# A change to a kernel

A Trainium2 kernel in raw Bass. Each change is traced through the code before it is run; then its result is given, and at the end why.

## The inputs

From the reference program:

~~~python
kernel_name = 'mk_early_fusion_embed_d1_tok_img1024_r4_794f15'
~~~

The reference program's inputs, by name, type and shape:

~~~text
x: float32 [16, 3, 96, 96]
x_txt: int32 [16, 32]
L0_tok_W: float32 [256, 768]
L0_tok_b: float32 [256]
L0_txt_weight_l: float32 [32000, 128]
L0_txt_weight_r: float32 [128, 256]
L0_attn_W_q: float32 [256, 1024]
L0_attn_W_k: float32 [256, 1024]
L0_attn_W_v: float32 [256, 1024]
L0_attn_W_gate: float32 [256, 1024]
L0_attn_b_gate: float32 [1024]
L0_attn_W_o: float32 [1024, 256]
L0_ffn_Wg: float32 [256, 8]
L0_ffn_W1: float32 [8, 256, 512]
L0_ffn_b1: float32 [8, 512]
L0_ffn_W2: float32 [8, 512, 256]
L0_ffn_b2: float32 [8, 256]
~~~

## The kernel

This version passes the check below. Parts that the changes do not touch are left out, as marked.

~~~python
from contextlib import ExitStack
import numpy as np
import concourse.bass as bass
from concourse import mybir
F32 = mybir.dt.float32
F32R = mybir.dt.float32r
I32 = mybir.dt.int32
U32 = mybir.dt.uint32
ALU = mybir.AluOpType
ACT = mybir.ActivationFunctionType
AX_X = mybir.AxisListType.X
P = 128
B, NP, NT = 16, 36, 32
T = NP + NT
TOK = B * T
D, PD = 256, 768
KE = 128
VOCAB = 32000
H, DK = 16, 64
HP = H // 2
E, FH = 8, 512
DC, PC, FC = D // P, PD // P, FH // P
HALF = TOK // 2
GB = 4
G = B // GB
GT = GB * T
# ... lines 27 to 34 left out
RT = -(-TOK // P)
DUP = RT * P - TOK
PICKS = 2
A = PICKS * RT
NB = (PICKS * TOK - E) // P + E
BN = -(-TOK // P)
XQ = -(-HALF // P)
XTAIL = HALF - (XQ - 1) * P
EARLY_W = 3
def build(nc, x_idx, patches, w_tok, b_tok, w_l, w_r, w_attn, w_o, w_gate, w_ffn, b_ffn, out, xrows):
    with ExitStack() as ctx:
# ... lines 46 to 48 left out
        def sb(name, shape, dt=F32, at=None):
            c = cursor if at is None else at
            t = nc.alloc_sbuf_tensor_at(name, shape, dt, offset=c[0])
            c[0] += -(-int(np.prod(shape[1:])) * 4 // 32) * 32
            assert c[0] <= nc.sbuf_usable_end
            return t
        hT = sb("hT", [P, DC, TOK])
# ... lines 56 to 58 left out
        oT = sb("oT", [P, HP, TOK])
        wo = sb("wo", [P, HP, D])
        end_o = cursor[0]
        causal = sb("causal", [P, 2, GT])
        causal_bits = sb("causal_bits", [P, 2, GT], U32)
        first = sb("first", [P, HALF])
        ident = sb("ident", [P, P])
        mean_w = sb("mean_w", [P, P])
        ones = sb("ones", [P, 1])
        eps = sb("eps", [P, 1])
        warm = sb("warm", [P, 1])
        btok = sb("btok", [P, DC])
        u_ok = sb("u_ok", [P, B])
        ok_col = sb("ok_col", [P, 1])
        ok_sum = sb("ok_sum", [1, 1], I32)
        wg = sb("wg", [P, DC, E])
# ... lines 75 to 81 stand in the diff
        row_no = sb("row_no", [P, PICKS, RT])
        ones_e = sb("ones_e", [P, E])
        spare_no = sb("spare_no", [P, 1])
        lgT = sb("lgT", [E, TOK])
        lg = sb("lg", [P, RT, E])
        pr = sb("pr", [P, RT, E])
        top = sb("top", [P, RT, 8])
        topi = sb("topi", [P, RT, 8], U32)
        topf = sb("topf", [P, RT, 8])
        rs = sb("rs", [P, 3, RT])
        idx_i = sb("idx_i", [P, G], I32)
# ... lines 93 to 107 left out
        kU = [sb(f"kU{i}", [P, TOK]) for i in range(2)]
        ln_end = cursor[0]
        qA = [sb(f"qA{i}", [P, TOK]) for i in range(2)]
        vb = [sb(f"vb{i}", [P, B, P]) for i in range(2)]
        pb = [sb(f"pb{i}", [P, 2, GT]) for i in range(2)]
# ... lines 113 to 118 left out
        over = [start_w]
        w1 = sb("w1", [P, E, 2 * WF], at=over)
        assert EARLY_W * 2 * WF * 4 <= start - start_w
        bias = sb("bias", [P, E, FH + D], at=over)
        xrow = sb("xrow", [P, 2, XQ, D], at=over)
        hrow = sb("hrow", [P, 2, XQ, D], at=over)
        cursor[0] = max(cursor[0], over[0])
        over = [start_o]
        share = sb("share", [P, PICKS, RT], at=over)
        share_hi = sb("share_hi", [P, PICKS, RT], F32R, at=over)
        share_lo = sb("share_lo", [P, PICKS, RT], F32R, at=over)
# ... lines 130 to 136 stand in the diff
        pos_i = sb("pos_i", [P, A], I32, at=over)
        place_of = sb("place_of", [P, A], at=over)
        border = sb("border", [P, A], at=over)
        in_block = sb("in_block", [P, A, NB], at=over)
        at_place = sb("at_place", [P, A, P], F32R, at=over)
        entry = sb("entry", [P, A, 3, NB], F32R, at=over)
# ... lines 143 to 145 left out
        gather_u = sb("gather_u", [P, NB], U32, at=over)
        scatter_u = sb("scatter_u", [P, NB], U32, at=over)
# ... lines 148 to 158 left out
        xc = sb("xc", [P, 2, DC, HALF])
        std = sb("std", [P, 2, HALF])
        vT = nc.alloc_sbuf_tensor_at("vT", [P, TOK], F32, offset=at_xc)
        over = [start]
# ... lines 163 to 169 left out
        ps = ctx.enter_context(nc.psum_tensor("ps", [P, 8, 512], F32))
        def slot(k, n=GT):
            return ps[:, 2 * k:2 * k + 2, 0:n]
        def half(t, c, lead=()):
            return t[(slice(None),) + lead + (slice(c * HALF, (c + 1) * HALF),)].rearrange(
                "p (j n) -> p j n", j=2)
        def banks(t):
            return t.rearrange("p (j n) -> p j n", j=2)
        def squares(c):
# ... lines 179 to 184 stand in the diff
        s_const = sem("s_const")
        s_gt_mm, s_gt = sem("s_gt_mm"), sem("s_gt")
        s_patch_mm, s_text_mm, s_emb, s_txt = sem("s_patch_mm"), sem("s_text_mm"), sem("s_emb"), sem("s_txt")
        s_mean, s_xc, s_sq, s_var, s_std = sem("s_mean"), sem("s_xc"), sem("s_sq"), sem("s_var"), sem("s_std")
        s_rstd, s_xn, s_xnhi, s_xnlo = sem("s_rstd"), sem("s_xn"), sem("s_xnhi"), sem("s_xnlo")
# ... lines 190 to 193 left out
        s_vt, s_vmm, s_v, s_pmm, s_p, s_omm, s_o = (sem(n) for n in ("s_vt", "s_vmm", "s_v", "s_pmm", "s_p", "s_omm", "s_o"))
        s_okcol, s_okmm, s_ok, s_way = sem("s_okcol"), sem("s_okmm"), sem("s_ok"), sem("s_way")
        s_womm, s_h2 = sem("s_womm"), sem("s_h2")
        s_rows_mm, s_rows, s_xrows, s_hrows = sem("s_rows_mm"), sem("s_rows"), sem("s_xrows"), sem("s_hrows")
        s_lgmm, s_lgt, s_lgtok, s_prob, s_exps = (sem(n) for n in ("s_lgmm", "s_lgt", "s_lgtok", "s_prob", "s_exps"))
        s_pick, s_count, s_share, s_off, s_place, s_entry, s_tabmm, s_owner, s_tab = (
            sem(n) for n in ("s_pick", "s_count", "s_share", "s_off", "s_place", "s_entry", "s_tabmm", "s_owner", "s_tab"))
# ... lines 201 to 208 left out
        def early(n, count):
            return isinstance(n, int) and n < count
# ... lines 211 to 215 left out
        def _(sp):
# ... lines 217 to 225 left out
            for hp in range(HP):
# ... lines 227 to 229 left out
                if hp == 1:
                    sp.dma_start(wo[:], w_o).then_inc(s_wo, 16)
                    sp.dma_start(wg[:], w_gate).then_inc(s_wg, 16)
# ... lines 233 to 236 left out
            with sp.If(in_range < P):
                with sp.Fori(0, HP) as hp:
# ... lines 239 to 242 left out
            sp.wait_ge(s_o, 4 * HP)
            sp.dma_start(w1[:, EARLY_W:], w_ffn[EARLY_W:].rearrange("e p n -> p e n")).then_inc(s_experts, 16)
            sp.dma_start(bias[:], b_ffn.to_broadcast([P, E * (FH + D)])).then_inc(s_bias, 16)
            def rows(dram, t, c, done):
                at = c * HALF
# ... lines 248 to 255 stand in the diff
            sp.wait_ge(s_xrows, 64)
            sp.wait_ge(s_hrows, 80)
            sp.wait_ge(s_added, 16 * NB)
        def three(pe, outs, pairs):
            for n, dst in enumerate(outs):
                for i, (shi, slo, mhi, mlo) in enumerate(pairs):
# ... lines 262 to 266 left out
        def _(pe):
# ... lines 268 to 277 left out
            def embed_text(c):
                if c == 0:
                    pe.wait_ge(s_const, 5)
                    pe.wait_ge(s_gath, 16 * G)
                    for g in range(G):
                        last = pe.transpose(ps[:, 7, g * P:(g + 1) * P], gath[:, g, :], ident[:])
                    last.then_inc(s_gt_mm, 1)
                    pe.wait_ge(s_gt, 1)
                    pe.wait_ge(s_wr, 32)
                for m in range(DC):
# ... lines 288 to 306 stand in the diff
                                         start=(m == 0), stop=(m == DC - 1))
                last.then_inc(s_var, 1)
            def project(hp, par, mat, c):
                k = proj_slot(hp, mat, c)
                pairs = [(whi[par][:, mat, m, :], wlo[par][:, mat, m, :],
                          [half(xnhi, c, (m,))[:, j, :] for j in range(2)],
                          [half(xnlo, c, (m,))[:, j, :] for j in range(2)]) for m in range(DC)]
                three(pe, [ps[:, 2 * k + j, 0:GT] for j in range(2)], pairs).then_inc(s_proj, 1)
            def first_projections():
# ... lines 316 to 320 left out
                pe.wait_ge(s_std, 2)
# ... lines 322 to 326 left out
            def projections(hp, par):
                pe.wait_ge(s_wlo, hp + 1)
                pe.wait_ge(s_qraw, 2 * hp)
                pe.wait_ge(s_vt, 2 * hp)
# ... lines 331 to 349 left out
            def turn_values(hp, g):
                pe.wait_ge(s_vt, 2 * hp + 1 + g // 2)
                if not (early(hp, 1) and g == 0):
                    pe.wait_ge(s_v, 4 * hp + g)
                for b in range(GB):
# ... lines 355 to 369 stand in the diff
                pe.wait_ge(s_p, 4 * a + g + 1)
                pe.wait_ge(s_v, 4 * a + g + 1)
                if not (early(a, 1) and g == 0):
                    pe.wait_ge(s_o, 4 * a + g)
                for b in range(GB):
                    for h in range(2):
                        last = pe.matmul(ps[DK * h:DK * (h + 1), 7, b * T:(b + 1) * T],
                                         vb[par][0:T, GB * g + b, DK * h:DK * (h + 1)],
                                         pb[g % 2][0:T, h, b * T:(b + 1) * T], start=True, stop=True)
                last.then_inc(s_omm, 1)
            def pair_step(hp, par):
                projections(hp, par)
                for g in range(G):
                    turn_values(hp, g)
                    if g + 1 < G:
                        pair_scores(hp - 1, 1 - par, g + 1)
                    mix(hp - 1, 1 - par, g)
            embed_patches(0)
# ... lines 388 to 397 stand in the diff
            pair_step(1, 1)
            with pe.Fori(2, HP, 2) as i:
                pair_step(i, 0)
                pair_step(i + 1, 1)
# ... lines 402 to 409 stand in the diff
                    pe.wait_ge(s_gdone, hp + 1)
                    for mat in range(MATS):
                        pe.wait_ge(s_gread, 4 * hp + mat + 1)
                        for c in range(2):
                            for j in range(2):
                                for m in range(DC):
                                    w = wraw[0][:, (mat * DC + m) * P:(mat * DC + m + 1) * P]
                                    last = pe.matmul(ps[:, 2 * c + j, 0:GT], w, half(gx, c, (m,))[:, j, :],
                                                     start=(m == 0), stop=(m == DC - 1))
                        last.then_inc(s_gproj, 1)
                    with pe.Fori(0, T) as d:
                        pe.wait_ge(s_gterm, T * hp + d + 1)
                        for c in range(2):
                            for j in range(2):
                                last = pe.matmul(ps[:, 2 * c + j, 0:GT], head_sum[:], half(gprod, c)[:, j, :],
                                                 start=True, stop=True)
                        last.then_inc(s_gbc, 1)
            pe.wait_ge(s_ok, 1)
# ... lines 428 to 452 stand in the diff
                    for m in range(DC):
                        t0 = (0 if src is xc else c * HALF) + q * P
                        cols = src[:, c, m, t0:t0 + w] if src is xc else src[:, m, t0:t0 + w]
# ... lines 456 to 472 stand in the diff
                if not early(b, 2):
                    pe.wait_ge(s_xt, b - 1)
                for m in range(DC):
                    last = pe.transpose(ps[:, 7 * par, m * P:(m + 1) * P], xg[par][:, m * P:(m + 1) * P], ident[:])
# ... lines 477 to 498 left out
            def down(b, par):
                e = expert_of(b)
                pe.wait_ge(s_hr, b + 1)
                if not early(b, 2):
# ... lines 503 to 507 left out
                last.then_inc(s_dn, 1)
            def block_step(b, par):
                up(b + 1, 1 - par)
# ... lines 511 to 536 stand in the diff
                    pe.wait_ge(s_entry, a // RT + 1)
                last = pe.matmul(ps[:, 6, 0:3 * NB], at_place[:, a, :], entry[:, a].rearrange("p v b -> p (v b)"),
                                 start=(a == 0), stop=(a == A - 1))
# ... lines 540 to 545 stand in the diff
            up(1, 1)
            turn_x(2, 0)
            turn_h(0, 0)
# ... lines 549 to 561 left out
        def _(act):
            def embed_patches(c):
                act.wait_ge(s_patch_mm, c + 1)
                for m in range(DC):
                    last = act.activation(
                        hT[:, m, c * HALF:(c + 1) * HALF].rearrange("p (b t) -> p b t", t=T)[:, :, 0:NP],
# ... lines 568 to 581 stand in the diff
            def split_pair(hp, par, wload):
                act.wait_ge(s_wload[par], wload)
                if not early(hp, 2):
                    act.wait_ge(s_proj, 2 * MATS * (hp - 1))
                act.activation(whi[par][:].rearrange("p a b n -> p (a b n)"), wraw[par][:, 0:WA], ACT.Copy)
                act.activation(bneg[par][:], wraw[par][:, WA:WA + 1], ACT.Copy, scale=-1.0).then_inc(s_whi, 1)
            def evacuate_gate(hp, par, c):
# ... lines 589 to 591 left out
                if not early(hp, 1):
# ... lines 593 to 598 left out
                act.activation(u_g[:, tok].rearrange("p (b t) -> p b t", t=T)[:, :, 1:T],
                               e_g[:, tok].rearrange("p (b t) -> p b t", t=T)[:, :, 1:T],
                               ACT.Copy, bias=1.0).then_inc(s_u, 1)
            def evacuate_q(hp, c):
# ... lines 603 to 605 left out
                act.activation(half(qraw, c), slot(proj_slot(hp, QUERY, c)), ACT.Copy).then_inc(s_qraw, 1)
            def evacuate_vt(hp, c):
# ... lines 608 to 610 left out
                act.activation(half(vT, c), slot(proj_slot(hp, VALUE, c)), ACT.Copy).then_inc(s_vt, 1)
            def evacuate_v(hp, par, g):
# ... lines 613 to 615 left out
                act.activation(vb[par][0:T, GB * g:GB * (g + 1), :].rearrange("p b n -> p (b n)"), ps[0:T, 6, :], ACT.Copy).then_inc(s_v, 1)
            def evacuate_o(a, g):
                act.wait_ge(s_omm, 4 * a + g + 1)
                act.activation(oT[:, bass.ds(a, 1), g * GT:(g + 1) * GT], ps[:, 7:8, 0:GT], ACT.Copy).then_inc(s_o, 1)
            def pair_step(hp, par, wload, tail=False):
# ... lines 621 to 633 left out
                for g in range(G):
                    evacuate_v(hp, par, g)
                    evacuate_o(hp - 1, g)
            act.wait_ge(s_const, 4)
            load_table(ACT.Sqrt)
            act.wait_ge(s_wr, 32)
# ... lines 640 to 653 stand in the diff
            split_pair(1, 1, 16)
            evacuate_q(0, 1)
            evacuate_vt(0, 1)
            evacuate_v(0, 0, 0)
            pair_step(1, 1, 32)
            with act.Fori(2, HP - 2, 2) as i:
                pair_step(i, 0, 8 * i + 16)
                pair_step(i + 1, 1, 8 * i + 32)
            pair_step(HP - 2, 0, 16 * (HP // 2))
            pair_step(HP - 1, 1, 0, tail=True)
            for g in range(G):
                evacuate_o(HP - 1, g)
            def general():
                with act.Fori(0, HP) as hp:
                    act.wait_ge(s_gw, 16 * hp + 16)
                    act.wait_ge(s_gdone, hp + 1)
                    act.activation(bneg[0][:], wraw[0][:, WA:WA + 1], ACT.Copy, scale=-1.0).then_inc(s_gset, 1)
# ... lines 671 to 679 left out
            def rows(n, t, c, banks3, tail):
                act.wait_ge(s_rows_mm, n + 1)
                act.activation(t[:, c, 0:4].rearrange("p (a q) d -> p a (q d)", a=2),
                               ps[:, banks3:banks3 + 2, :], ACT.Copy)
                act.activation(t[0:XTAIL, c, 4], ps[0:XTAIL, tail, 0:D], ACT.Copy).then_inc(s_rows, 1)
            def relu(b, par):
                act.wait_ge(s_th, b + 1)
                if not early(b, 2):
                    act.wait_ge(s_dn, b - 1)
                act.activation(hr[par][:], ps[:, 3 + par, :], ACT.Relu).then_inc(s_hr, 1)
            def scale(b, par):
                act.wait_ge(s_yb, b + 1)
                if not early(b, 2):
                    act.wait_ge(s_added, 16 * b - 16)
# ... lines 694 to 714 stand in the diff
            relu(0, 0)
            relu(1, 1)
            scale(0, 0)
# ... lines 718 to 728 left out
        def _(dve):
            links = [0]
            def link(ins):
                links[0] += 1
                ins.then_inc(s_link, 1)
                dve.wait_ge(s_link, links[0])
            dve.wait_ge(s_idx_in, 16)
            link(dve.tensor_copy(idx_f[:], idx_i[:]))
            link(dve.tensor_scalar(idx_n[:], idx_f[:], 0.0, float(VOCAB), ALU.is_lt, ALU.mult))
            link(dve.tensor_tensor(idx_f[:], idx_f[:], idx_n[:], ALU.add))
            dve.tensor_scalar(idx_u[:], idx_f[:], 0.0, float(VOCAB - 1), ALU.max, ALU.min).then_inc(s_idx, 1)
# ... lines 740 to 742 left out
            def embed_text(c):
                dve.wait_ge(s_text_mm, c + 1)
                for m in range(DC):
                    last = dve.tensor_copy(
# ... lines 747 to 773 stand in the diff
            def decay(hp, par):
                for c in range(2):
                    dve.wait_ge(s_u, 2 * hp + c + 1)
                    if not early(hp, 1):
                        dve.wait_ge(s_a, 4 * hp - 2 + 2 * c)
                    dve.tensor_tensor_scan(U[:, c * HALF:(c + 1) * HALF], u_g[:, c * HALF:(c + 1) * HALF], first[:],
                                           1.0, ALU.mult, ALU.add).then_inc(s_scan, 1)
                    dve.wait_ge(s_scan, 2 * hp + c + 1)
                    dve.wait_ge(s_proj, proj_done(hp, KEY, c))
                    if c == 0 and not early(hp, 2):
                        dve.wait_ge(s_pmm, 4 * hp - 4)
                    dve.tensor_tensor(half(kU[par], c), slot(proj_slot(hp, KEY, c)), half(U, c), ALU.mult).then_inc(s_ku, 1)
                dve.wait_ge(s_uok, hp + 1)
                dve.scalar_tensor_tensor(u_ok[:], U[:].rearrange("p (b t) -> p b t", t=T)[:, :, T - 1], U_LIMIT,
                                         u_ok[:], ALU.is_le, ALU.mult).then_inc(s_uok, 1)
            def invert(hp, g):
# ... lines 790 to 800 stand in the diff
                mask(hp - 1, 0)
                for g in range(3):
                    invert(hp, g)
                mask(hp - 1, 1)
                invert(hp, 3)
                mask(hp - 1, 2)
# ... lines 807 to 818 stand in the diff
            decay(0, 0)
            for g in range(G):
                invert(0, g)
            pair_step(1, 1)
            with dve.Fori(2, HP, 2) as i:
                pair_step(i, 0)
                pair_step(i + 1, 1)
            dve.wait_ge(s_uok, HP + 1)
            dve.tensor_reduce(ok_col[:], u_ok[:], AX_X, ALU.min).then_inc(s_okcol, 1)
# ... lines 828 to 834 stand in the diff
                dve.wait_ge(s_qa, 2 * HP)
                dve.tensor_tensor(gx[:], xnhi[:].bitcast(F32), xnlo[:].bitcast(F32), ALU.add)
# ... lines 837 to 841 left out
                def by_batch(t):
                    return t[:].rearrange("p (b t) -> p b t", t=T)
                with dve.Fori(0, HP) as hp:
# ... lines 845 to 854 left out
                    with dve.Fori(0, T, 2) as d:
                        for i in range(2):
                            dve.tensor_tensor(gprod[:], gq[:], gk[i][:], ALU.mult).then_inc(s_gterm, 1)
# ... lines 858 to 862 left out
                            dve.wait_ge(s_gbc, T * hp + d + i + 1)
                            for c in range(2):
                                dve.tensor_tensor(half(gprod, c), slot(c), half(gv[i], c), ALU.mult)
                            dve.drain()
                            dve.tensor_tensor(gsum[:], gsum[:], gprod[:], ALU.add)
                            dve.drain()
                    dve.tensor_copy(oT[:, bass.ds(hp, 1), :], gsum[:].unsqueeze(1))
                    dve.drain().then_inc(s_gdone, 1)
            in_range = dve.value_load(ok_sum[0:1, 0:1], min_val=0, max_val=P)
# ... lines 872 to 891 stand in the diff
            dve.tensor_tensor(lg[:], logits, wide(rs[:, 0, :]), ALU.subtract).then_inc(s_prob, 1)
            dve.wait_ge(s_exps, 1)
            link(dve.tensor_reduce(rs[:, 1, :], pr[:], AX_X, ALU.add))
            link(dve.reciprocal(rs[:, 1, :], rs[:, 1, :]))
            link(dve.tensor_tensor(pr[:], pr[:], wide(rs[:, 1, :]), ALU.mult))
            for r in range(RT):
                last = dve.max(top[:, r, :], pr[:, r, :])
            link(last)
            for r in range(RT):
                last = dve.max_index(topi[:, r, :], top[:, r, :], pr[:, r, :])
            link(last)
# ... lines 903 to 911 stand in the diff
                                   rs[:, 2, :].unsqueeze(1).to_broadcast([P, PICKS, RT]), ALU.mult))
            dve.memset(share[0:DUP, :, RT - 1], 0.0).then_inc(s_share, 1)
            dve.wait_ge(s_share, 2)
            dve.tensor_tensor(share_lo[:], share[:], share_hi[:].bitcast(F32), ALU.subtract).then_inc(s_share, 1)
            flat = "p e a -> p (e a)"
            dve.wait_ge(s_count, 1)
            link(dve.tensor_scalar(total[:], ps[:, 5, 0:A * E].rearrange("p (a e) -> p e a", e=E), float(D), None,
# ... lines 919 to 934 stand in the diff
            link(dve.tensor_scalar(pos_i[:], pos_i[:], P - 1, None, ALU.bitwise_and))
            link(dve.tensor_copy(place_of[:], pos_i[:]))
            link(dve.tensor_tensor(border[:], pos[:], place_of[:], ALU.subtract))
            dve.tensor_tensor(in_block[:], block_start[:].unsqueeze(1).to_broadcast([P, A, NB]),
                              border[:].unsqueeze(2).to_broadcast([P, A, NB]), ALU.is_equal).then_inc(s_off, 1)
            for i in range(PICKS):
                a = slice(i * RT, (i + 1) * RT)
                dve.tensor_tensor(at_place[:, a], place[:].unsqueeze(1).to_broadcast([P, RT, P]),
                                  place_of[:, a].unsqueeze(2).to_broadcast([P, RT, P]), ALU.is_equal
# ... lines 944 to 947 left out
            dve.tensor_scalar(owner_i[:], owner[:], -1.0, None, ALU.add).then_inc(s_owner, 1)
            dve.wait_ge(s_tabmm, 1)
            link(dve.tensor_copy(table[:], ps[:, 6, 0:3 * NB].rearrange("p (v b) -> p v b", b=NB)))
            dve.tensor_scalar(gather_u[:], table[:, 0, :], -1.0, 0.0, ALU.add, ALU.max).then_inc(s_tab, 1)
            link(dve.tensor_scalar(tab[:, 0, :], table[:, 0, :], 0.5, None, ALU.is_lt))
            link(dve.tensor_scalar(tab[:, 0, :], tab[:, 0, :], spare_no[:], -1.0, ALU.mult, ALU.add))
            dve.tensor_tensor(scatter_u[:], table[:, 0, :], tab[:, 0, :], ALU.add).then_inc(s_tab, 1)
            dve.tensor_tensor(shares[:], table[:, 1, :], table[:, 2, :], ALU.add).then_inc(s_tab, 1)
# ... lines 956 to 1001 left out
        def _(pool):
            pool.memset(ident[:], 0.0).then_inc(s_const, 1)
            pool.memset(mean_w[:], 1.0 / D).then_inc(s_const, 1)
            pool.memset(eps[:], LN_EPS).then_inc(s_const, 1)
# ... lines 1006 to 1019 left out
            pool.affine_select(out=keep, in_=keep, compare_op=ALU.is_ge, fill=0.0, base=0,
                               pattern=[[0, 2 * GB], [1, T]], channel_multiplier=-1).then_inc(s_const, 1)
# ... lines 1022 to 1026 left out
            def scale_q(hp, par):
                for c in range(2):
# ... lines 1029 to 1033 left out
                    pool.tensor_tensor(qA[par][:, tok], qraw[:, tok], invU[:, tok], ALU.mult).then_inc(s_qa, 1)
# ... lines 1035 to 1039 left out
            pool.memset(u_g[:].rearrange("p (b t) -> p b t", t=T)[:, :, 0:1], 0.0).then_inc(s_first, 1)
# ... lines 1041 to 1043 left out
            with pool.Fori(2, HP - 2, 2) as i:
                pair_step(i, 0)
                pair_step(i + 1, 1)
            pair_step(HP - 2, 0)
            pair_step(HP - 1, 1, tail=True)
            def iota(t, pattern, base, step=0):
# ... lines 1050 to 1056 stand in the diff
            iota(row_no[:, :, 0:RT - 1], [[0, PICKS], [P, RT - 1]], 1, 1)
            iota(row_no[:, :, RT - 1:RT], [[0, PICKS], [0, 1]], TOK - P + 1, 1)
            iota(spare_no[:], [[0, 1]], TOK + 1, 1)
            pool.memset(ones_e[:], 1.0)
            pool.memset(seg[:], 1.0)
# ... lines 1062 to 1068 stand in the diff
            pool.wait_ge(s_share, 3)
            pool.wait_ge(s_const, 7)
            for i in range(PICKS):
                a = slice(i * RT, (i + 1) * RT)
                for v, t in enumerate((row_no, share_hi, share_lo)):
                    t = t[:, i] if v == 0 else t[:, i].bitcast(F32)
                    last = pool.tensor_tensor(entry[:, a, v, :], in_block[:, a],
                                              t.unsqueeze(2).to_broadcast([P, RT, NB]), ALU.mult)
# ... lines 1077 to 1084 left out
            def scatter(b):
# ... lines 1086 to 1088 left out
                pool.indirect_dma_start(out=out,
                                        out_offset=bass.IndirectOffsetOnAxis(ap=scatter_u[:, b:b + 1], axis=0),
                                        in_=ys[b % 2][:], in_offset=None, bounds_check=TOK + P - 1,
                                        compute_op=ALU.add).then_inc(s_added, 16)
            pool.wait_ge(s_tab, 1)
            pool.wait_ge(s_xrows, 64)
# ... lines 1095 to 1097 left out
            pool.wait_ge(s_hrows, 80)
# ... lines 1099 to 1102 left out
def kernel(x, x_txt, L0_tok_W, L0_tok_b, L0_txt_weight_l, L0_txt_weight_r, L0_attn_W_q, L0_attn_W_k, L0_attn_W_v,
# ... lines 1104 to 1109 left out
    def rows(w, n):
        w = a(w)
        return w.reshape(n, P, w.shape[-1]).transpose(1, 0, 2)
# ... lines 1113 to 1130 left out
    ins = {n: nc.dram_tensor(n, v.shape, mybir.dt.from_np(v.dtype), kind="ExternalInput").ap()
           for n, v in arrays.items()}
    out = nc.dram_tensor("out", (TOK + P, D), F32, kind="ExternalOutput").ap()
    xrows = nc.dram_tensor("xrows", (TOK, D), F32, kind="Internal").ap()
# ... lines 1135 to 1137 left out
~~~

## The check

Each version is built for the chip and then run in the instruction-level simulator with its race detector on. The run must end, and the outputs must be finite and agree with the reference within bounds. A version can fail by a data race, a semaphore race, a deadlock, NaN or inf, wrong values, a read of memory that it has not written, or a refusal by the build. The simulator fills memory that was never written with NaN and refuses most reads of bytes that still belong to an earlier tile. The race detector takes semaphore waits and drains, with what follows from them, as order. Queue order serves between TensorE's matmuls and transposes, except in the row-tile case below; on another engine it does not order a compute instruction's write after an earlier compute instruction's read, whatever the distance. It also counts as data races, when nothing orders them, two engines on one PSUM bank and 32-partition quadrant, reads included; two matmuls from different row tiles of one tiling mode into one bank and quadrant; and two Pool instructions in which different Q7 cores both read or both write the same 16 partitions, the cores being counted from each operand's start partition. A wait on an engine's compute instruction covers its earlier compute instructions. Most reads of SBUF or PSUM bytes last written under another tensor's name are refused, padding included.

## Change 1, to the kernel above

~~~diff
--- before.py
+++ after.py
@@ -75,7 +75,7 @@
         tri = sb("tri", [P, P])
         expert_no = sb("expert_no", [P, PICKS, RT, E])
         seg = sb("seg", [P, E, A])
-        steps = sb("steps", [P, E, BN - 1])
+        steps = sb("steps", [P, E, BN])
         block_start = sb("block_start", [P, NB])
         block_no = sb("block_no", [P, NB, E])
         place = sb("place", [P, P])
@@ -130,7 +130,7 @@
         pick = sb("pick", [P, PICKS, RT, E], at=over)
         total = sb("total", [P, E, A], at=over)
         upto = sb("upto", [P, E, A], at=over)
-        more = sb("more", [P, E, BN - 1], at=over)
+        more = sb("more", [P, E, BN], at=over)
         blocks = sb("blocks", [P, 3, E], at=over)
         pos_e = sb("pos_e", [P, A, E], at=over)
         pos = sb("pos", [P, A], at=over)
@@ -179,6 +179,16 @@
             return oT[:, DC * c:DC * (c + 1), 0:HALF]
         def rstd(c):
             return oT[:, 2 * DC + c, 0:HALF]
+        def squares_of(g):
+            return oT[:, DC * (g % 2):DC * (g % 2 + 1), 0:GT]
+        def rstd_of(g):
+            return oT[:, 2 * DC + g % 2, 0:GT]
+        def centred(g):
+            return xc[:, g // 2, :, (g % 2) * GT:(g % 2 + 1) * GT]
+        def std_of(g):
+            return std[:, g // 2, (g % 2) * GT:(g % 2 + 1) * GT]
+        def group(t, g):
+            return t[:, :, g * GT:(g + 1) * GT]
         s_idx_in, s_idx, s_gath = sem("s_idx_in"), sem("s_idx"), sem("s_gath")
         s_emb_in = [sem(f"s_emb_in{i}") for i in range(EP + 1)]
         s_wr, s_wo, s_wg = sem("s_wr"), sem("s_wo"), sem("s_wg")
@@ -248,8 +258,8 @@
                 sp.dma_start(dram[at:at + (XQ - 1) * P].rearrange("(q p) d -> p q d", p=P), t[:, c, 0:XQ - 1]
                              ).then_inc(done, 16)
                 sp.dma_start(dram[at + (XQ - 1) * P:at + HALF], t[0:XTAIL, c, XQ - 1]).then_inc(done, 16)
-            for n, (dram, t, c, done) in enumerate(((xrows, xrow, 0, s_xrows), (out, hrow, 0, s_hrows),
-                                                    (out, hrow, 1, s_hrows), (xrows, xrow, 1, s_xrows))):
+            for n, (dram, t, c, done) in enumerate(((out, hrow, 0, s_hrows), (out, hrow, 1, s_hrows),
+                                                    (xrows, xrow, 0, s_xrows), (xrows, xrow, 1, s_xrows))):
                 sp.wait_ge(s_rows, n + 1)
                 rows(dram, t, c, done)
             sp.dma_start(out[TOK:TOK + P], hrow[:, 0, 0]).then_inc(s_hrows, 16)
@@ -288,19 +298,16 @@
                     last = pe.matmul(ps[:, 4 * c + 2 + m, 0:HB * NT], wr[:, m * P:(m + 1) * P],
                                      gT[:, c * HB * NT:(c + 1) * HB * NT], start=True, stop=True)
                 last.then_inc(s_text_mm, 1)
-            def mean(k, c):
-                if k == 0:
-                    pe.wait_ge(s_emb, c + 1)
-                    pe.wait_ge(s_txt, c + 1)
-                else:
-                    pe.wait_ge(s_h2, 2 * (c + 1))
+            def mean(c):
+                pe.wait_ge(s_emb, c + 1)
+                pe.wait_ge(s_txt, c + 1)
                 for j in range(2):
                     for m in range(DC):
                         last = pe.matmul(ps[:, 4 * c + j, 0:GT], mean_w[:], half(hT, c, (m,))[:, j, :],
                                          start=(m == 0), stop=(m == DC - 1))
                 last.then_inc(s_mean, 1)
-            def variance(k, c):
-                pe.wait_ge(s_sq, 2 * k + c + 1)
+            def variance(c):
+                pe.wait_ge(s_sq, c + 1)
                 for j in range(2):
                     for m in range(DC):
                         last = pe.matmul(ps[:, 4 * c + j, 0:GT], mean_w[:], banks(squares(c)[:, m, :])[:, j, :],
@@ -355,15 +362,18 @@
                     t = slice((GB * g + b) * T, (GB * g + b + 1) * T)
                     last = pe.transpose(ps[0:T, 6, b * P:(b + 1) * P], vT[:, t], ident[:])
                 last.then_inc(s_vmm, 1)
-            def pair_scores(a, par, g):
+            def pair_scores(a, par, g, bank=4):
                 pe.wait_ge(s_qa, 2 * a + 1 + g // 2)
-                if not (early(a, 1) and g == 0):
+                if early(a, HP) and a == HP - 1 and g:
+                    pe.wait_ge(s_p, 4 * a + g - 1)
+                    pe.wait_ge(s_vt, 2 * HP)
+                elif not (early(a, 1) and g == 0):
                     pe.wait_ge(s_p, 4 * a + g)
                 for h in range(2):
                     rows = slice(DK * h, DK * (h + 1))
                     for b in range(GB):
                         t = slice((GB * g + b) * T, (GB * g + b + 1) * T)
-                        last = pe.matmul(ps[0:T, 4 + h, b * T:(b + 1) * T], kU[par][rows, t], qA[par][rows, t],
+                        last = pe.matmul(ps[0:T, bank + h, b * T:(b + 1) * T], kU[par][rows, t], qA[par][rows, t],
                                          start=True, stop=True)
                 last.then_inc(s_pmm, 1)
             def mix(a, par, g):
@@ -388,10 +398,10 @@
             embed_patches(1)
             embed_text(0)
             embed_text(1)
-            mean(0, 0)
-            mean(0, 1)
-            variance(0, 0)
-            variance(0, 1)
+            mean(0)
+            mean(1)
+            variance(0)
+            variance(1)
             first_projections()
             pe.wait_ge(s_qraw, 2)
             turn_values(0, 0)
@@ -402,8 +412,10 @@
             pe.wait_ge(s_okcol, 1)
             pe.matmul(ps[0:1, 0, 0:1], ok_col[:, 0:1], ones[:, 0:1], start=True, stop=True).then_inc(s_okmm, 1)
             for g in range(G):
-                pair_scores(HP - 1, 1, g)
-                mix(HP - 1, 1, g)
+                pair_scores(HP - 1, 1, g, bank=4 - 2 * (g % 2))
+                if g:
+                    mix(HP - 1, 1, g - 1)
+            mix(HP - 1, 1, G - 1)
             def general():
                 with pe.Fori(0, HP) as hp:
                     pe.wait_ge(s_gw, 16 * hp + 16)
@@ -428,25 +440,59 @@
             in_range = pe.value_load(ok_sum[0:1, 0:1], min_val=0, max_val=P)
             with pe.If(in_range < P):
                 general()
-            def out_projection(c, m, js=(0, 1)):
-                for j in js:
-                    for a in range(HP):
-                        last = pe.matmul(ps[:, 4 * c + 2 * m + j, 0:GT], wo[:, a, m * P:(m + 1) * P],
-                                         half(oT, c, (a,))[:, j, :], start=(a == 0), stop=(a == HP - 1))
-                if js[-1] == 1:
-                    last.then_inc(s_womm, 1)
+            def out_projection(g, m):
+                if g >= 2:
+                    pe.wait_ge(s_h2, 2 * (g - 2) + m + 1)
+                if m == 0 and g >= 1:
+                    pe.wait_ge(s_o, 4 * (HP - 1) + g + 1)
+                for a in range(HP):
+                    last = pe.matmul(ps[:, 2 * (g % 2) + m, 0:GT], wo[:, a, m * P:(m + 1) * P],
+                                     oT[:, a, g * GT:(g + 1) * GT], start=(a == 0), stop=(a == HP - 1))
+                last.then_inc(s_womm, 1)
+            def mean_of(g):
+                pe.wait_ge(s_h2, 2 * (g + 1))
+                if g >= 2:
+                    pe.wait_ge(s_std, 2 + g - 1)
+                for m in range(DC):
+                    last = pe.matmul(ps[:, 4 + g % 2, 0:GT], mean_w[:], group(hT, g)[:, m, :],
+                                     start=(m == 0), stop=(m == DC - 1))
+                last.then_inc(s_mean, 1)
+            def variance_of(g):
+                pe.wait_ge(s_sq, 2 + g + 1)
+                for m in range(DC):
+                    last = pe.matmul(ps[:, 4 + g % 2, 0:GT], mean_w[:], squares_of(g)[:, m, :],
+                                     start=(m == 0), stop=(m == DC - 1))
+                last.then_inc(s_var, 1)
+            def logits(g):
+                pe.wait_ge(s_xn, 2 + g + 1)
+                if g >= 2:
+                    pe.wait_ge(s_lgt, g - 1)
+                for m in range(DC):
+                    last = pe.matmul(ps[0:E, 6 + g % 2, 0:GT], wg[:, m, :], centred(g)[:, m, :],
+                                     start=(m == 0), stop=(m == DC - 1))
+                last.then_inc(s_lgmm, 1)
             pe.wait_ge(s_wo, 16)
-            pe.wait_ge(s_o, 4 * HP - 2)
+            pe.wait_ge(s_wg, 16)
+            pe.wait_ge(s_o, 4 * (HP - 1) + 1)
+            pe.wait_ge(s_p, 4 * HP)
             pe.wait_ge(s_way, 1)
             out_projection(0, 0)
             out_projection(0, 1)
-            pe.wait_ge(s_o, 4 * HP)
-            pe.wait_ge(s_p, 4 * HP)
-            out_projection(1, 0, (0,))
-            mean(1, 0)
-            out_projection(1, 0, (1,))
-            variance(1, 0)
+            out_projection(1, 0)
+            mean_of(0)
             out_projection(1, 1)
+            variance_of(0)
+            out_projection(2, 0)
+            mean_of(1)
+            out_projection(2, 1)
+            variance_of(1)
+            out_projection(3, 0)
+            mean_of(2)
+            logits(0)
+            out_projection(3, 1)
+            variance_of(2)
+            mean_of(3)
+            logits(1)
             def turn_rows(n, src, c, banks3):
                 for q in range(XQ):
                     w = P if q < XQ - 1 else XTAIL
@@ -456,17 +502,11 @@
                         o = (q % 2) * D + m * P
                         last = pe.transpose(ps[0:w, banks3[q // 2], o:o + P], cols, ident[:])
                 last.then_inc(s_rows_mm, 1)
-            def logits(c, bank):
-                for j in range(2):
-                    for m in range(DC):
-                        last = pe.matmul(ps[0:E, bank + j, 0:GT], wg[:, m, :], banks(xc[:, c, m, :])[:, j, :],
-                                         start=(m == 0), stop=(m == DC - 1))
-                last.then_inc(s_lgmm, 1)
             def turn_logits():
-                pe.wait_ge(s_lgt, 2)
+                pe.wait_ge(s_lgt, G)
                 for r in range(RT):
                     t0 = min(r * P, TOK - P)
-                    last = pe.transpose(ps[:, 2, r * E:(r + 1) * E], lgT[:, t0:t0 + P], ident[0:E, 0:E])
+                    last = pe.transpose(ps[:, 4, r * E:(r + 1) * E], lgT[:, t0:t0 + P], ident[0:E, 0:E])
                 last.then_inc(s_lgtok, 1)
             def turn_x(b, par):
                 pe.wait_ge(s_gx[par], 8 * b + 16 - 8 * par)
@@ -511,26 +551,27 @@
                 turn_x(b + 2, par)
                 turn_h(b, par)
                 down(b - 1, 1 - par)
-            pe.wait_ge(s_xn, 3)
-            pe.wait_ge(s_wg, 16)
-            logits(0, 0)
-            mean(1, 1)
-            turn_rows(0, xc, 0, (2, 3, 6))
-            variance(1, 1)
-            pe.wait_ge(s_lgt, 1)
-            turn_rows(1, hT, 0, (0, 1, 7))
+            pe.wait_ge(s_h2, 2 * G)
+            turn_rows(0, hT, 0, (0, 1, 2))
+            variance_of(3)
+            logits(2)
+            logits(3)
+            pe.wait_ge(s_std, 2 + G - 1)
+            turn_logits()
             pe.wait_ge(s_rows, 1)
-            turn_rows(2, hT, 1, (2, 3, 6))
-            pe.wait_ge(s_xn, 4)
-            logits(1, 4)
-            pe.wait_ge(s_rows, 3)
-            turn_logits()
-            turn_rows(3, xc, 1, (0, 1, 7))
+            turn_rows(1, hT, 1, (0, 1, 2))
+            pe.wait_ge(s_lgt, G)
+            turn_rows(2, xc, 0, (6, 7, 3))
+            pe.wait_ge(s_rows, 2)
+            turn_rows(3, xc, 1, (0, 1, 2))
             pe.wait_ge(s_const, 7)
             pe.wait_ge(s_pick, 1)
             picks = pick[:].rearrange("p i r e -> p (i r e)")
+            pe.wait_ge(s_prob, 1)
             pe.matmul(ps[:, 4, 0:A * E], tri[:], picks, start=True, stop=True)
+            pe.wait_ge(s_std, 2 + G)
             pe.matmul(ps[:, 5, 0:A * E], mean_w[:], picks, start=True, stop=True).then_inc(s_count, 1)
+            pe.wait_ge(s_rows, 3)
             for a in range(A):
                 if a % RT == 0:
                     pe.wait_ge(s_place, a // RT + 1)
@@ -540,6 +581,7 @@
             last.then_inc(s_tabmm, 1)
             pe.wait_ge(s_owner, 1)
             pe.wait_ge(s_experts, 16 * (EARLY_W + 1))
+            pe.wait_ge(s_rows, 4)
             turn_x(0, 0)
             turn_x(1, 1)
             up(0, 0)
@@ -568,14 +610,14 @@
                         ps[:, 4 * c + m, 0:HB * NP].rearrange("p (b t) -> p b t", t=NP),
                         ACT.Identity, bias=btok[:, m:m + 1])
                 last.then_inc(s_emb, 1)
-            def square(k, c):
-                act.wait_ge(s_xc, 2 * k + c + 1)
+            def square(c):
+                act.wait_ge(s_xc, c + 1)
                 act.activation(squares(c), xc[:, c], ACT.Square).then_inc(s_sq, 1)
-            def deviation(k, c):
-                act.wait_ge(s_var, 2 * k + c + 1)
+            def deviation(c):
+                act.wait_ge(s_var, c + 1)
                 act.activation(banks(std[:, c, :]), slot(2 * c), ACT.Sqrt, bias=eps[:]).then_inc(s_std, 1)
-            def split_stream(k, c):
-                act.wait_ge(s_xn, 2 * k + c + 1)
+            def split_stream(c):
+                act.wait_ge(s_xn, c + 1)
                 act.activation(xnhi[:, :, c * HALF:(c + 1) * HALF], xc[:, c], ACT.Copy).then_inc(s_xnhi, 1)
             def load_table(func):
                 act.activation(warm[:], eps[:], func)
@@ -640,14 +682,14 @@
             embed_patches(0)
             embed_patches(1)
             split_pair(0, 0, 16)
-            square(0, 0)
-            square(0, 1)
-            deviation(0, 0)
-            deviation(0, 1)
+            square(0)
+            square(1)
+            deviation(0)
+            deviation(1)
             load_table(ACT.Exp)
-            split_stream(0, 0)
+            split_stream(0)
             evacuate_gate(0, 0, 0)
-            split_stream(0, 1)
+            split_stream(1)
             evacuate_q(0, 0)
             evacuate_vt(0, 0)
             evacuate_gate(0, 0, 1)
@@ -694,21 +736,34 @@
                 col = shares[:, b:b + 1] if isinstance(b, int) else shares[:, bass.ds(b, 1)]
                 act.activation(ys[par][:], yb[par][:], ACT.Copy, scale=col).then_inc(s_ys, 1)
             load_table(ACT.Sqrt)
-            square(1, 0)
-            deviation(1, 0)
-            act.wait_ge(s_lgmm, 1)
-            act.activation(half(lgT, 0), ps[0:E, 0:2, 0:GT], ACT.Copy).then_inc(s_lgt, 1)
-            square(1, 1)
-            rows(0, xrow, 0, 2, 6)
-            deviation(1, 1)
+            def square_of(g):
+                act.wait_ge(s_xc, 2 + g + 1)
+                act.activation(squares_of(g), centred(g), ACT.Square).then_inc(s_sq, 1)
+            def deviation_of(g):
+                act.wait_ge(s_var, 2 + g + 1)
+                act.activation(std_of(g), ps[:, 4 + g % 2, 0:GT], ACT.Sqrt, bias=eps[:]).then_inc(s_std, 1)
+            def copy_logits(g):
+                act.wait_ge(s_lgmm, g + 1)
+                act.activation(lgT[:, g * GT:(g + 1) * GT], ps[0:E, 6 + g % 2, 0:GT], ACT.Copy).then_inc(s_lgt, 1)
+            square_of(0)
+            deviation_of(0)
+            square_of(1)
+            deviation_of(1)
+            square_of(2)
+            copy_logits(0)
+            deviation_of(2)
+            square_of(3)
+            copy_logits(1)
+            rows(0, hrow, 0, 0, 2)
+            deviation_of(3)
             load_table(ACT.Exp)
-            rows(1, hrow, 0, 0, 7)
-            rows(2, hrow, 1, 2, 6)
-            act.wait_ge(s_lgmm, 2)
-            act.activation(half(lgT, 1), ps[0:E, 4:6, 0:GT], ACT.Copy).then_inc(s_lgt, 1)
+            copy_logits(2)
+            copy_logits(3)
+            rows(1, hrow, 1, 0, 2)
             act.wait_ge(s_prob, 1)
             act.activation(pr[:], lg[:], ACT.Exp).then_inc(s_exps, 1)
-            rows(3, xrow, 1, 0, 7)
+            rows(2, xrow, 0, 6, 3)
+            rows(3, xrow, 1, 0, 2)
             act.wait_ge(s_share, 1)
             act.activation(share_hi[:], share[:], ACT.Copy).then_inc(s_share, 1)
             act.wait_ge(s_tab, 3)
@@ -747,27 +802,23 @@
                         hT[:, m, c * HALF:(c + 1) * HALF].rearrange("p (b t) -> p b t", t=T)[:, :, NP:T],
                         ps[:, 4 * c + 2 + m, 0:HB * NT].rearrange("p (b t) -> p b t", t=NT))
                 last.then_inc(s_txt, 1)
-            def centre(k, c):
-                dve.wait_ge(s_mean, 2 * k + c + 1)
-                if k == 0:
-                    dve.wait_ge(s_emb, c + 1)
-                    dve.wait_ge(s_txt, c + 1)
-                else:
-                    dve.wait_ge(s_h2, 2 * (c + 1))
+            def centre(c):
+                dve.wait_ge(s_mean, c + 1)
+                dve.wait_ge(s_emb, c + 1)
+                dve.wait_ge(s_txt, c + 1)
                 for m in range(DC):
                     last = dve.tensor_tensor(banks(xc[:, c, m, :]), half(hT, c, (m,)), slot(2 * c), ALU.subtract)
                 last.then_inc(s_xc, 1)
-            def normalise(k, c):
-                n = 2 * k + c
-                dve.wait_ge(s_std, n + 1)
+            def normalise(c):
+                dve.wait_ge(s_std, c + 1)
                 dve.reciprocal(rstd(c), std[:, c, :]).then_inc(s_rstd, 1)
-                dve.wait_ge(s_rstd, n + 1)
-                dve.wait_ge(s_sq, n + 1)
+                dve.wait_ge(s_rstd, c + 1)
+                dve.wait_ge(s_sq, c + 1)
                 for m in range(DC):
                     last = dve.tensor_tensor(xc[:, c, m, :], xc[:, c, m, :], rstd(c), ALU.mult)
                 last.then_inc(s_xn, 1)
-            def split_stream(k, c):
-                dve.wait_ge(s_xnhi, 2 * k + c + 1)
+            def split_stream(c):
+                dve.wait_ge(s_xnhi, c + 1)
                 tok = slice(c * HALF, (c + 1) * HALF)
                 dve.tensor_tensor(xnlo[:, :, tok], xc[:, c], xnhi[:, :, tok].bitcast(F32), ALU.subtract
                                   ).then_inc(s_xnlo, 1)
@@ -790,11 +841,11 @@
                 if not early(hp, 1):
                     dve.wait_ge(s_qa, 2 * hp - 1 + g // 2)
                 dve.reciprocal(invU[:, g * GT:(g + 1) * GT], U[:, g * GT:(g + 1) * GT]).then_inc(s_a, 1)
-            def mask(a, g):
+            def mask(a, g, bank=4):
                 dve.wait_ge(s_pmm, 4 * a + g + 1)
                 if not (early(a, 1) and g < 2):
                     dve.wait_ge(s_omm, 4 * a + g - 1)
-                dve.tensor_tensor(pb[g % 2][0:T].bitcast(U32), ps[0:T, 4:6, 0:GT].bitcast(U32), causal_bits[0:T],
+                dve.tensor_tensor(pb[g % 2][0:T].bitcast(U32), ps[0:T, bank:bank + 2, 0:GT].bitcast(U32), causal_bits[0:T],
                                   ALU.bitwise_and).then_inc(s_p, 1)
             def pair_step(hp, par):
                 decay(hp, par)
@@ -807,12 +858,12 @@
                 mask(hp - 1, 3)
             embed_text(0)
             embed_text(1)
-            centre(0, 0)
-            centre(0, 1)
-            normalise(0, 0)
-            split_stream(0, 0)
-            normalise(0, 1)
-            split_stream(0, 1)
+            centre(0)
+            centre(1)
+            normalise(0)
+            split_stream(0)
+            normalise(1)
+            split_stream(1)
             dve.wait_ge(s_const, 6)
             dve.tensor_scalar(causal_bits[:].bitcast(I32), causal[:], -1.0, None, ALU.mult)
             dve.wait_ge(s_first, 1)
@@ -828,7 +879,7 @@
             dve.wait_ge(s_okmm, 1)
             dve.tensor_copy(ok_sum[:], ps[0:1, 0, 0:1]).then_inc(s_ok, 1)
             for g in range(G):
-                mask(HP - 1, g)
+                mask(HP - 1, g, bank=4 - 2 * (g % 2))
             dve.wait_ge(s_ok, 1)
             def general():
                 dve.wait_ge(s_o, 4 * HP)
@@ -872,20 +923,42 @@
             with dve.If(in_range < P):
                 general()
             dve.drain().then_inc(s_way, 1)
-            def residual(c, m):
-                dve.wait_ge(s_womm, 2 * c + m + 1)
-                dve.tensor_tensor(half(hT, c, (m,)), half(hT, c, (m,)), slot(2 * c + m), ALU.add).then_inc(s_h2, 1)
+            def residual(g, m):
+                dve.wait_ge(s_womm, 2 * g + m + 1)
+                dve.tensor_tensor(group(hT, g)[:, m, :], group(hT, g)[:, m, :], ps[:, 2 * (g % 2) + m, 0:GT], ALU.add
+                                  ).then_inc(s_h2, 1)
+            def centre_of(g):
+                dve.wait_ge(s_mean, 2 + g + 1)
+                dve.wait_ge(s_h2, 2 * (g + 1))
+                dve.tensor_tensor(centred(g), group(hT, g),
+                                  ps[:, 4 + g % 2, 0:GT].unsqueeze(1).to_broadcast([P, DC, GT]), ALU.subtract
+                                  ).then_inc(s_xc, 1)
+            def normalise_of(g):
+                dve.wait_ge(s_std, 2 + g + 1)
+                dve.reciprocal(rstd_of(g), std_of(g)).then_inc(s_rstd, 1)
+                dve.wait_ge(s_rstd, 2 + g + 1)
+                dve.wait_ge(s_sq, 2 + g + 1)
+                dve.tensor_tensor(centred(g), centred(g), rstd_of(g).unsqueeze(1).to_broadcast([P, DC, GT]), ALU.mult
+                                  ).then_inc(s_xn, 1)
             residual(0, 0)
             residual(0, 1)
-            centre(1, 0)
             residual(1, 0)
-            normalise(1, 0)
+            centre_of(0)
             residual(1, 1)
-            centre(1, 1)
-            normalise(1, 1)
+            normalise_of(0)
+            residual(2, 0)
+            centre_of(1)
+            residual(2, 1)
+            normalise_of(1)
+            residual(3, 0)
+            centre_of(2)
+            residual(3, 1)
+            centre_of(3)
+            normalise_of(2)
+            normalise_of(3)
             def wide(t):
                 return t.unsqueeze(2).to_broadcast([P, RT, E])
-            logits = ps[:, 2, 0:RT * E].rearrange("p (r e) -> p r e", e=E)
+            logits = ps[:, 4, 0:RT * E].rearrange("p (r e) -> p r e", e=E)
             dve.wait_ge(s_const, 7)
             dve.wait_ge(s_lgtok, 1)
             link(dve.tensor_reduce(rs[:, 0, :], logits, AX_X, ALU.max))
@@ -903,9 +976,9 @@
             link(dve.tensor_copy(topf[:], topi[:]))
             def by_pick(t):
                 return t[:, :, 0:PICKS].rearrange("p r i -> p i r")
-            link(dve.tensor_tensor(pick[:], expert_no[:],
-                                   by_pick(topf).unsqueeze(3).to_broadcast([P, PICKS, RT, E]), ALU.is_equal))
-            dve.memset(pick[0:DUP, :, RT - 1, :], 0.0).then_inc(s_pick, 1)
+            dve.tensor_tensor(pick[:], expert_no[:],
+                              by_pick(topf).unsqueeze(3).to_broadcast([P, PICKS, RT, E]), ALU.is_equal
+                              ).then_inc(s_pick, 1)
             link(dve.tensor_tensor(rs[:, 2, :], top[:, :, 0], top[:, :, 1], ALU.add))
             link(dve.reciprocal(rs[:, 2, :], rs[:, 2, :]))
             link(dve.tensor_tensor(share[:], by_pick(top),
@@ -919,16 +992,16 @@
                                    ALU.mult))
             link(dve.tensor_tensor_scan(upto[:].rearrange(flat), seg[:].rearrange(flat), total[:].rearrange(flat),
                                         0.0, ALU.mult, ALU.add))
-            link(dve.tensor_tensor(more[:], upto[:, :, A - 1:A].to_broadcast([P, E, BN - 1]), steps[:], ALU.is_gt))
+            link(dve.tensor_tensor(more[:], upto[:, :, A - 1:A].to_broadcast([P, E, BN]), steps[:], ALU.is_gt))
             link(dve.tensor_reduce(blocks[:, 0, :], more[:], AX_X, ALU.add))
-            link(dve.tensor_scalar(blocks[:, 0, :], blocks[:, 0, :], 1.0, None, ALU.add))
             link(dve.tensor_tensor_scan(blocks[:, 1, :], ones_e[:], blocks[:, 0, :], 0.0, ALU.mult, ALU.add))
             link(dve.tensor_tensor(blocks[:, 1, :], blocks[:, 1, :], blocks[:, 0, :], ALU.subtract))
-            link(dve.tensor_scalar(blocks[:, 2, :], blocks[:, 1, :], float(P), None, ALU.mult))
             link(dve.tensor_tensor(upto[:], upto[:], total[:], ALU.subtract))
-            link(dve.tensor_tensor(upto[:], upto[:], blocks[:, 2, :].unsqueeze(2).to_broadcast([P, E, A]), ALU.add))
+            link(dve.scalar_tensor_tensor(upto[:], blocks[:, 1, :].unsqueeze(2).to_broadcast([P, E, A]), float(P),
+                                          upto[:], ALU.mult, ALU.add))
             link(dve.tensor_tensor(pos_e[:], ps[:, 4, 0:A * E].rearrange("p (a e) -> p a e", e=E),
                                    upto[:].rearrange("p e a -> p a e"), ALU.add))
+            dve.wait_ge(s_pick, 1)
             link(dve.tensor_tensor(pos_e[:], pos_e[:], pick[:].rearrange("p i r e -> p (i r) e"), ALU.mult))
             link(dve.tensor_reduce(pos[:], pos_e[:], AX_X, ALU.add))
             link(dve.tensor_copy(pos_i[:], pos[:]))
@@ -1050,7 +1123,7 @@
                 return pool.iota(t, pattern=pattern, base=base, channel_multiplier=step,
                                  allow_small_or_imprecise_dtypes=True)
             iota(expert_no[:], [[0, PICKS], [0, RT], [1, E]], 0)
-            iota(steps[:], [[0, E], [P, BN - 1]], P)
+            iota(steps[:], [[0, E], [P, BN]], 0)
             iota(block_start[:], [[P, NB]], 0)
             iota(block_no[:], [[1, NB], [0, E]], 0)
             iota(place[:], [[1, P]], 0)
@@ -1062,7 +1135,9 @@
             pool.memset(tri[:], 1.0).then_inc(s_link2, 1)
             pool.wait_ge(s_link2, 2)
             pool.memset(seg[:, :, 0:1], 0.0)
+            pool.memset(steps[:, :, 0:1], -1.0)
             pool.memset(row_no[0:DUP, :, RT - 1:RT], 0.0)
+            pool.memset(expert_no[0:DUP, :, RT - 1, :], -1.0)
             pool.affine_select(out=tri[:], in_=tri[:], compare_op=ALU.is_gt, fill=0.0, base=0,
                                pattern=[[1, P]], channel_multiplier=-1).then_inc(s_const, 1)
             pool.wait_ge(s_off, 1)
~~~

### Trace

1. Hunks in diff order.
- `steps` and `more` widen from BN-1 = 8 to BN = 9 columns per expert.
- Group views `squares_of`, `rstd_of` (over `oT`), `centred`, `std_of`, `group`.
- SP row stores go hrow 0, hrow 1, xrow 0, xrow 1.
- First-norm helpers lose argument k.
- `pair_scores`/`mask` take a bank; the last pair alternates banks 4-5 and 2-3, with scores one group ahead of `mix`.
- Out-projection, norm and logits run by group g = 0..3: banks 0-3, 4-5 and 6-7.
- Row and logit turns are reordered on PE and ACT.
- `pick` drops its memset; `expert_no` gets -1 in the duplicate rows; block counting is rewritten.
- Pool gains memsets of `steps` and `expert_no`.

Sizes: T=68, TOK=1088, HALF=544, GT=272, RT=9, DUP=64, A=18, NB=24, XTAIL=32.

2. Last pair's scores, a=7. g=0 uses banks 4,5 and waits s_p≥28. g=1 uses 2,3 and waits s_p≥28 and s_vt≥16. g=2 waits s_p≥29 (mask 0 has read 4,5); g=3 waits s_p≥30 (mask 1 has read 2,3). Can a projection still be read in 2,3 at g=1? The value evacuation ends at s_vt 16 and covers earlier ACT reads. The key reads are DVE's `kU` multiplies in `decay`, before every `invert`; whether s_qa follows s_a sits in lines left out of `scale_q`, though `qA` needs `invU`. DVE also incremented s_okcol after all of that, and PE waits `pe.wait_ge(s_okcol, 1)` before this loop. That closes it without the hidden line. Row tiles h=0 and h=1 keep separate banks, as `bank + h` shows.

3. Is there a cycle there? PE order is S0 S1 M0 S2 M1 S3 M2 M3. Mask 2 waits s_omm≥29, which is M0, issued before S2. Mask 3 waits M1, before S3. S3 needs mask 1 only. ACT's tail evacuates each o in turn, as `mix` requires. No cycle.

4. Out-projection. `out_projection(0, m)` writes banks 0,1 after s_way, so the `ok_sum` read of bank 0 is over; s_p≥32 frees 2-5. It reads `oT` columns 0:272, complete at s_o≥29; group g waits s_o≥29+g. Groups 2 and 3 reuse a bank after s_h2≥2(g-2)+m+1: values 1, 2, 3, 4, and DVE's residual order gives exactly those counts.

5. Does `squares_of` clobber attention outputs still to be read? It writes slots 0-3, columns 0:272 only; `rstd_of` uses slots 4,5, same columns. Only group 0's projection reads these, and square 0 follows xc≥3, mean≥3, h2≥2, womm≥2. Groups 1 to 3 read columns 272 on. Square 2 reuses slots 0,1: xc≥5 follows mean 2, issued on PE after variance 0, so that read is done. Square 3 follows mean 3, after variance 1. `rstd_of(2)` rewrites slot 4, which DVE read in normalise 0: the chain normalise 0, centre 2 (s_xc), square 2, variance 2, deviation 2, s_std≥5 orders it with waits, not the queue. Slot 5 likewise through centre 3.

6. Banks 4,5. Mean 0 in bank 4, centre reads it, variance 0 overwrites it after s_sq≥3, deviation 0 reads it; mean 2 waits `s_std, 2 + g - 1` = 3. Mean 3 waits 4. Variances 2 and 3 wait s_sq 5 and 6, which follow their centres. No overlap by bank.

7. Cross-engine cycle, run by hand. PE: op10, mean0 (h2 2), op11, var0 (sq 3), op20, mean1 (h2 4), op21, var1 (sq 4), op30, mean2 (h2 6, std 3), logits0 (xn 3), op31, var2 (sq 5), mean3 (h2 8, std 4), logits1 (xn 4). DVE's residual(1,1) needs op11 and centre0 needs mean0: both earlier. Normalise0 needs var0, already issued before op20, so residual(2,0) is not stuck. Centre1 needs mean1, residual(2,1) needs op21, normalise1 needs var1. Centre2 needs mean2, residual(3,1) op31, centre3 mean3; then normalise2 and normalise3. ACT runs dev1, sq2, copy0, dev2, sq3, copy1, rows0, dev3: logits1 and turn_rows(0) precede var3 on PE, matching that order. It advances.

8. Banks 6,7. Logits1 writes bank 7 after the wait s_o≥32 at op30, so the last `evacuate_o` is done; bank 6 was freed by s_v, waited in `mix`. Logits2 and 3 wait lgt 1 and 2. Normalise3 needs dev3, which ACT reaches after rows0; rows0 needs only turn_rows(0), issued before. Good.

9. Row turns. turn_rows(0) takes banks 0,1,2 after h2≥8, so all residual reads are done. turn_logits uses bank 4 after std≥5 (dev2) and lgt≥4. turn_rows(1) waits rows≥1; turn_rows(2) uses 6,7,3 after lgt≥4, bank 3 free since h2≥8; turn_rows(3) waits rows≥2. ACT reads (0,1,2), (0,1,2), (6,7,3), (0,1,2) in that order, agreeing with PE. SP's n=0..3 matches hrow 0, hrow 1, xrow 0, xrow 1. ACT waits s_prob before rows 2; s_prob needs turn_logits, already issued. Totals stay s_xrows 64, s_hrows 64+16 = 80.

10. Bank reuse after that. `tri` into bank 4 waits s_prob, whose DVE instruction follows the last read of logits. Bank 5 waits std≥6 (dev3). The table matmul in bank 6 waits rows≥3. Block work in 0 and 7 waits rows≥4. The Trainium skill's PSUM page demands guarding by bank and quadrant; each reuse has such a guard. Banks in `up` and `down` are partly left out and unchanged.

11. Aliases. `vT` lies on `xc`; centre 0 writes `xc` after a PE semaphore later than every turn of vT, and later reads are of fresh `xc` bytes. If the scratch at `start_o` covers `oT`, `pick` and `share` are written after s_lgtok, which follows all normalises and variances. `hrow` chunk 0 is now written while `xc` and `std` live; the old `hrow` write also came before the last xc reads and without order against the old last normalise, so, for chunk 1 of `xc` and `std`, an overlap would already have raced there.

12. Counting. `steps` is 0,128,..,1024 with column 0 set to -1, so the count of n > steps is 1 plus thresholds 128..1024: the old value, max 9. A duplicate row has `expert_no` = -1, never equal to an index, so pick is 0 as before. `blocks[:, 1]`*P + upto is `(in0 * scalar) + in1`, with linked inputs. `blocks[:, 2]` is no longer written; the owner lines are left out, but `block_no` counts in units of one block, which fits `blocks[:, 1]`, not the multiplied row. `pick` is waited by s_pick before DVE reads it.

13. Pool memsets follow `pool.wait_ge(s_link2, 2)`, met after the tri memset and hence all earlier iotas; start partition 0 keeps cores aligned. DVE waits s_const≥7, incremented by the later affine_select. Operands: centre has one PSUM input; squares, std and logits shapes agree (2×272, 272, 8×272). Growth is 32 bytes in each of two regions; totals cannot be formed.

14. Weighed: no fault found. The riskiest access is the square write into `oT` while later groups are still projected, closed by `0:GT` lying in group 0's columns and the chain through `s_h2`. Residual doubt lies in the omitted owner lines and space. A pass is expected.

Verdict before the run: it passes the check (chance of passing: 87 in 100).

### Result

The version passed the check.

## Why change 1 passed

A near version failed with a data race:

~~~text
PsumBankConflict: PSUM bank conflict (core 0): PE WRITE(ps) and the earlier DVE READ(ps) both use PSUM bank 4, partitions 0-31, and nothing orders them: the earlier instruction is DVE instruction #42 and engine PE is only synchronized with DVE instructions through #38.
Prior Instruction I-2832 : DVE TensorTensor wait:S[s_pmm]>=2 out=[dt.uint32@pb1_105_set:[[544, 68], [1, 544]]] in=[dt.uint32@ps_set+2048:[[4096, 68], [512, 2], [1, 272]], dt.uint32@causal_bits_55_set:[[544, 68], [1, 544]]] op=AluOpType.bitwise_and  update:S[s_p]++1
[cut]
~~~

From that version to this one:

~~~diff
--- before.py
+++ after.py
@@ -365,6 +365,9 @@
             def pair_scores(a, par, g, bank=4):
                 pe.wait_ge(s_qa, 2 * a + 1 + g // 2)
-                if not (early(a, 1) and g == 0):
-                    pe.wait_ge(s_p, 4 * a + g - (bank == 2 or (early(a, HP) and g > 1)))
+                if early(a, HP) and a == HP - 1 and g:
+                    pe.wait_ge(s_p, 4 * a + g - 1)
+                    pe.wait_ge(s_vt, 2 * HP)
+                elif not (early(a, 1) and g == 0):
+                    pe.wait_ge(s_p, 4 * a + g)
                 for h in range(2):
                     rows = slice(DK * h, DK * (h + 1))
~~~

The easiest place to break was the relaxed `s_p` wait in `pair_scores`. With banks alternating, scores for group g ≥ 2 need only the mask of group g-2 finished, because that mask was the bank's last reader. With one bank pair, they need the mask of group g-1.

The passing code grants the shorter wait only under `early(a, HP) and a == HP - 1 and g`. Every other call except the very first group takes `pe.wait_ge(s_p, 4 * a + g)`.

The near version subtracted one under `bank == 2 or (early(a, HP) and g > 1)`. `pair_step(1, 1)` calls `pair_scores(0, ...)` with the plain integer a = 0 and default bank 4, so group 2 waited for `s_p` ≥ 1 instead of 2. The message's DVE instruction waits `S[s_pmm]>=2` and writes `pb1`: that is mask(0, 1). PE knew DVE only through #38. In `pair_step`, mask 0, three inverts and mask 1 follow each other, so #38 is mask 0 and #42 mask 1. PE could write bank 4 while mask 1 read it.

The deciding rule is that two engines on one PSUM bank and quadrant need an order; the check, the message and the Trainium skill's PSUM page agree. In the passing version `s_p` ≥ 2 supplies it.

On a chip. No chip run of this version is shown, and a pass in the simulator leaves that open.

The trace in hindsight. The forecast was right. Step 2 decided the risky wait for a = 7: `s_p` 28, 28, 29, 30 for the four groups, and banks 2-3 closed through `s_okcol`. It did not run the same branch for a = 0, where group 2 takes the other arm and needs 2; the near version broke there. Step 10 is off in one detail: the DVE instruction that raises `s_prob` is itself the last read of logits and does not follow it; the wait is still enough. Step 11 rested on left-out layout and a guess ("an overlap would already have raced there"); step 12's unwritten `blocks[:, 2]` rested on left-out owner lines. The pass settles those doubts, and step 14's about space, for the simulator and build.

To carry over. When a semaphore wait is shortened because PSUM banks now alternate in one call site, run the condition for every other caller, including a peeled first trip with integer arguments that still uses a single bank pair.
